# Graph attention layer over edges, followed by feed-forward and mixture-of-experts layers

A Trainium2 kernel in Tile, and a series of changes to it. Each change is traced through the code, then its result is given.

The kernel first loads edge endpoints in blocks of 512 (`T` = 4 slots of 128 partitions), builds the tables `srcT` and `relT` by TensorE transposes, and computes `flag` from the destination order in `df`. It then projects nodes into `kv_d`, `q_d` and `rn_d` in DRAM. One of two attention paths follows: `sorted_edges`, for destinations in ascending order, gathers rows with `srcT` and pipelines score, softmax and weighted sum per block; `any_edges` loops over node blocks and matches edges to nodes with the one-hot tiles `toN` and `toE`. In `sorted_edges` the generator `ffn` is advanced in steps between attention blocks. Tile derives the semaphores between engines from tile accesses, and tags with a fixed number of slots limit how far each stage runs ahead.

## The inputs

The reference program's inputs, by name, type and shape:

~~~text
x: float32 [6250, 256]
src: int32 [206250]
dst: int32 [206250]
edge_attr_64: float32 [206250, 64]
L0_gnn_Wq: float32 [256, 256]
L0_gnn_bq: float32 [256]
L0_gnn_Wk: float32 [256, 256]
L0_gnn_bk: float32 [256]
L0_gnn_Wv: float32 [256, 256]
L0_gnn_bv: float32 [256]
L0_gnn_We: float32 [256, 64]
L0_gnn_Wskip: float32 [256, 256]
L0_gnn_bskip: float32 [256]
L0_gnn_Wbeta: float32 [1, 768]
L0_gnn_ln1_g: float32 [256]
L0_gnn_ln1_b: float32 [256]
L0_gnn_ln2_g: float32 [256]
L0_gnn_ln2_b: float32 [256]
L0_gnn_W1: float32 [1024, 256]
L0_gnn_b1: float32 [1024]
L0_gnn_W2: float32 [256, 1024]
L0_gnn_b2: float32 [256]
L0_ffn_sW1: float32 [256, 256]
L0_ffn_sb1: float32 [256]
L0_ffn_sW2: float32 [256, 128]
L0_ffn_sb2: float32 [128]
L0_ffn_sW3: float32 [128, 256]
L0_ffn_sb3: float32 [256]
L0_ffn_eW1: float32 [4, 256, 128]
L0_ffn_eb1: float32 [4, 128]
L0_ffn_eW2: float32 [4, 128, 64]
L0_ffn_eb2: float32 [4, 64]
L0_ffn_eW3: float32 [4, 64, 256]
L0_ffn_eb3: float32 [4, 256]
L0_ffn_gW: float32 [256, 4]
L0_ffn_gb: float32 [4]
~~~

## The kernel

This version passes the check below. Parts that the changes do not touch are left out, as marked.

~~~python
import math
from contextlib import ExitStack
import concourse.bass as bass
import concourse.tile as tile
from concourse import mybir
from concourse.bass import ds
from concourse.masks import make_identity
from concourse._compat import with_exitstack
F32 = mybir.dt.float32
BF16 = mybir.dt.bfloat16
I32 = mybir.dt.int32
AF = mybir.ActivationFunctionType
ALU = mybir.AluOpType
AX = mybir.AxisListType
D = 256
H = 8
C = D // H
ED = 64
FF = 4 * D
NE = 4
NB = 125
T = 4
BE = 128 * T
NEG = -1.0e30
EPS = 1e-5
W = 8
GQ = 4
XW = 2 * D + ED + H + W
PR = C + ED + 2
KV_COLUMNS = [(0, 0, 512), (512, 512, 128), (768, 640, 64), (640, 704, 128), (832, 832, 192)]
ROWS = ["ln1_g", "ln1_b", "ln2_g", "ln2_b", "b2", "sb3", "wb1", "wb2", "wb3", "gb"]
@with_exitstack
def gnn_moe_layer(ctx: ExitStack, tc: tile.TileContext, a: dict, out: bass.AP):
    nc = tc.nc
    N = a["x"].shape[0]
    B = a["dst"].shape[0]
    NBLK = N // NB
    assert NBLK * NB == N
    PSUM = bass.MemoryType.PSUM
    dram = ctx.enter_context(tc.tile_pool(name="dram", bufs=1, space=bass.MemoryType.DRAM))
    const = ctx.enter_context(tc.tile_pool(name="const", bufs=1))
    kv_d = dram.tile([N, 2 * D], F32, name="kv_d")
    q_d = dram.tile([N + W, 5 * D // 2], F32, name="q_d")
    rn_d = dram.tile([N, 2 * D], F32, name="rn_d")
    at_d = dram.tile([N, D], F32, name="at_d")
    ident = const.tile([128, 128], F32, name="ident")
    make_identity(nc, ident)
    ident_h = const.tile([128, 128], BF16, name="ident_h")
    nc.vector.tensor_copy(ident_h, ident)
    eps = const.tile([128, 1], F32, name="eps")
    nc.vector.memset(eps, EPS)
    def layernorm(pool, dst, src, n):
        st = pool.tile([NB, n, 6], F32, name="ln_st")
        mv = pool.tile([NB, n, 2], F32, name="ln_mv")
        for j in range(n):
            nc.vector.bn_stats(st[:, j, :], src[:, j, :])
        for j in range(n):
            nc.vector.bn_aggr(mv[:, j, :], st[:, j, :])
        rs = pool.tile([NB, n], F32, name="ln_rs")
        nc.scalar.activation(rs, mv[:, :, 1], AF.Sqrt, bias=eps[:NB])
        nc.vector.reciprocal(rs, rs)
        for j in range(n):
            nc.vector.tensor_scalar(dst[:, j, :], src[:, j, :], mv[:, j, 0:1], rs[:, j : j + 1],
                                    op0=ALU.subtract, op1=ALU.mult)
    NT = B * T
    NG = (B + GQ - 1) // GQ
    tab = ctx.enter_context(tc.tile_pool(name="tab", bufs=1))
    srcT = tab.tile([128, B, T], I32, name="srcT")
    relT = tab.tile([128, B, T], BF16, name="relT")
    idq = tab.tile([128, NG], I32, name="idq")
    idp = tab.tile([128, NBLK, 2, 2], I32, name="idp")
    one = tab.tile([128, NBLK], F32, name="one")
    j3 = tab.tile([128, 1], F32, name="j3")
    flag = tab.tile([1, 1], I32, name="flag")
    rel_d = dram.tile([T // 2, B, 2, 128], BF16, name="rel_d")
    S = NT // NBLK
    SLACK = 24
    WIN = S + (NT - S * NBLK) + 2 * SLACK
    PL = SLACK + 1
    NP = PL + max(NT, S * (NBLK - 1) + WIN) + 1
    def tiles_to(b):
        return min(NT, S * b - SLACK + WIN + 1)
    with tc.tile_pool(name="lk", bufs=1) as lk, tc.tile_pool(name="lk2", bufs=2) as lk2, \
            tc.tile_pool(name="lk_ps", bufs=2, space=PSUM) as lkp:
        G = (B + 127) // 128
        F = lk.tile([128, NP], F32, name="F")
        L = lk.tile([128, NP], F32, name="L")
# ... lines 88 to 91 left out
        dm = lk.tile([128, G, 2], F32, name="dm")
        nc.vector.memset(dm, 0.0)
        for g in range(G):
            n = min(128, B - g * 128)
            gs = slice(g * 128, g * 128 + n)
            sdt = lk2.tile([128, 128, 2, T], I32, name="sdt")
            nc.sync.dma_start(sdt[:n], a["sd"][gs])
            df = lk2.tile([128, T, 128], F32, name="df")
            flat = df.rearrange("b t e -> b (t e)")
            nc.vector.tensor_copy(df[:n].rearrange("b t (p s) -> b (t p) s", s=T), sdt[:n, :, 1, :])
            sf = lk2.tile([128, T, 128], F32, name="sf")
            nc.vector.tensor_copy(sf[:n].rearrange("b t (p s) -> b (t p) s", s=T), sdt[:n, :, 0, :])
            rel = lk2.tile([128, T, 128], F32, name="rel")
            nc.vector.tensor_tensor(rel[:n], df[:n], df[:n, :, 0:1].to_broadcast([n, T, 128]), ALU.subtract)
            relb = lk2.tile([128, T, 128], BF16, name="relb")
            nc.vector.tensor_copy(relb[:n], rel[:n])
            nc.scalar.dma_start(rel_d[:, gs].rearrange("u b c e -> b u (c e)"),
                                relb[:n].rearrange("b (u c) e -> b u (c e)", c=2))
            dd = lk2.tile([128, T * 128 - 1], F32, name="dd")
# ... lines 111 to 113 left out
            for t in range(T):
                tp = lkp.tile([128, 2, 128], F32, name="tp")
                nc.tensor.transpose(tp[:, 0, :n], rel[:n, t, :], ident[:n, :n])
                nc.tensor.transpose(tp[:, 1, :n], sf[:n, t, :], ident[:n, :n])
                nc.vector.tensor_copy(relT[:, gs, t], tp[:, 0, :n])
                nc.vector.tensor_copy(srcT[:, gs, t], tp[:, 1, :n])
            for v, e in ((Ft, 0), (Lt, 127)):
                for t in range(T):
                    eb = lk2.tile([128, 128], F32, name="eb")
                    nc.vector.tensor_copy(eb[:n], df[:n, t, e : e + 1].to_broadcast([n, 128]))
                    bc = lkp.tile([128, 128], F32, name="bc")
                    nc.tensor.matmul(bc[:, :n], eb[:n], ident[:n, :n], start=True, stop=True)
                    nc.vector.tensor_copy(v.rearrange("p (b t) -> p b t", t=T)[:, gs, t], bc[:, :n])
        def seen(v, off):
            return bass.AP(v.tensor, v[:, off : off + 1].offset, [v.ap[0], (S, NBLK), (1, 1)])
        d1 = lk.tile([128, NT], F32, name="d1")
        nid = lk.tile([128, NBLK], F32, name="nid")
        nc.gpsimd.iota(nid, pattern=[[NB, NBLK]], base=0, channel_multiplier=1, allow_small_or_imprecise_dtypes=True)
        n0 = lk.tile([128, NBLK], F32, name="n0")
        nc.gpsimd.iota(n0, pattern=[[NB, NBLK]], base=0, channel_multiplier=0, allow_small_or_imprecise_dtypes=True)
        e1 = lk.tile([128, NBLK, 1], F32, name="e1")
# ... lines 135 to 148 left out
        bad = lk.tile([128, len(checks)], F32, name="bad")
        ext = lk.tile([128, len(checks)], F32, name="ext")
# ... lines 151 to 156 left out
        nbad = lk.tile([128, 1], F32, name="nbad")
        nc.vector.tensor_reduce(nbad, bad, AX.X, ALU.add)
        ones = lk.tile([128, 1], F32, name="ones")
        nc.vector.memset(ones, 1.0)
        tot = lkp.tile([1, 1], F32, name="tot", bufs=1)
        nc.tensor.matmul(tot, nbad, ones, start=True, stop=True)
        nc.vector.tensor_scalar(flag, tot, 0.5, None, op0=ALU.is_lt)
        pw = lk.tile([128, 128 // W], F32, name="pw")
        nc.gpsimd.iota(pw, pattern=[[-W, 128 // W]], base=0, channel_multiplier=1, allow_small_or_imprecise_dtypes=True)
        own = lk.tile([128, T // 2, GQ, 2], F32, name="own")
# ... lines 167 to 170 left out
        jrow = lk.tile([128, 1], F32, name="jrow")
        nc.vector.tensor_reduce(jrow, pw, AX.X, ALU.add)
        p3 = lk.tile([128, 2, W], F32, name="p3")
        nc.gpsimd.iota(p3, pattern=[[-32, 2], [-3, W]], base=0, channel_multiplier=1, allow_small_or_imprecise_dtypes=True)
        in3 = lk.tile([128, 2, W], F32, name="in3")
# ... lines 176 to 180 left out
        fp = lk.tile([128, NG * GQ * T], F32, name="fp")
# ... lines 182 to 187 left out
        fq = lk.tile([128, NG], F32, name="fq")
        nc.vector.tensor_reduce(fq, fp.rearrange("p (g s) -> p g s", s=GQ * T), AX.X, ALU.add)
        nc.vector.tensor_scalar(idq, fq, jrow[:, 0:1], None, op0=ALU.add)
        step = lk.tile([128, NP], F32, name="step")
        cum = lk.tile([128, NP], F32, name="cum")
# ... lines 193 to 199 left out
        def near(v, off):
            return bass.AP(v.tensor, v[:, off : off + 1].offset, [v.ap[0], (S, NBLK), (1, WIN - 1)])
        rw = lk.tile([128, NBLK, 2], F32, name="rw")
        hit = lk.tile([128, NBLK, WIN - 1], F32, name="hit")
# ... lines 204 to 213 left out
    with tc.tile_pool(name="p1c", bufs=1) as p1c, tc.tile_pool(name="p1", bufs=3) as p1, \
            tc.tile_pool(name="p1_tr", bufs=2, space=PSUM) as p1_tr, \
            tc.tile_pool(name="p1_mm", bufs=2, space=PSUM) as p1_mm:
        wp = p1c.tile([128, 2, 4 * D], F32, name="wp")
        wsrc = a["wproj"].rearrange("(k p) n -> p k n", p=128)
        bp = p1c.tile([NB, 4 * D], F32, name="bp")
# ... lines 220 to 225 left out
        zq = p1c.tile([W, 5 * D // 2], F32, name="zq")
        nc.vector.memset(zq, 0.0)
        nc.sync.dma_start(q_d[N : N + W, :], zq)
        for b in range(NBLK):
            rows = slice(b * NB, (b + 1) * NB)
            xt = p1.tile([NB, 1, D], F32, name="xt")
            nc.sync.dma_start(xt[:, 0, :], a["x"][rows, :])
            rn = p1.tile([NB, 2, D], F32, name="rn")
            layernorm(p1, rn[:, 1:2, :], xt, 1)
            tp = p1_tr.tile([128, 2, NB], F32, name="tp")
            for k in range(2):
                nc.tensor.transpose(tp[:, k, :], rn[:, 1, k * 128 : (k + 1) * 128], ident[:NB, :NB])
            xT = p1.tile([128, 2, NB], F32, name="xT")
            nc.scalar.copy(xT, tp)
            qs = p1_mm.tile([NB, 2 * D], F32, name="qs")
            kv = p1_mm.tile([NB, 2 * D], F32, name="kv")
# ... lines 242 to 244 left out
            qt = p1.tile([NB, 5 * D // 2], F32, name="qt")
            nc.vector.scalar_tensor_tensor(qt[:, 0:D], qs[:, 0:D], scale, bp[:, 0:D], op0=ALU.mult, op1=ALU.add)
            nc.vector.tensor_tensor(rn[:, 0, :], qs[:, D:], bp[:, D : 2 * D], ALU.add)
            kvt = p1.tile([NB, 2 * D], F32, name="kvt")
# ... lines 249 to 251 left out
            qr = p1.tile([NB, D], F32, name="qr")
# ... lines 253 to 258 left out
    p3c = ctx.enter_context(tc.tile_pool(name="p3c", bufs=1))
    w1 = p3c.tile([128, 2, FF], F32, name="w1")
    nc.sync.dma_start(w1, a["w1T"].rearrange("(k p) n -> p k n", p=128))
    w2 = p3c.tile([128, FF // 128, D], F32, name="w2")
    nc.scalar.dma_start(w2, a["w2T"].rearrange("(k p) n -> p k n", p=128))
    s1w = p3c.tile([128, 2, D], F32, name="s1w")
    nc.sync.dma_start(s1w, a["sW1"].rearrange("(k p) n -> p k n", p=128))
    s2w = p3c.tile([128, 2, 128], F32, name="s2w")
    nc.scalar.dma_start(s2w, a["sW2"].rearrange("(k p) n -> p k n", p=128))
    s3w = p3c.tile([128, D], F32, name="s3w")
    nc.sync.dma_start(s3w, a["sW3"])
    e1w = p3c.tile([128, NE, 2, 128], F32, name="e1w")
    nc.scalar.dma_start(e1w.rearrange("p e k n -> p (e k) n"), a["eW1"].rearrange("e (k p) n -> p (e k) n", p=128))
    e2w = p3c.tile([128, NE, 64], F32, name="e2w")
    nc.sync.dma_start(e2w, a["eW2"].rearrange("e p n -> p e n"))
    e3w = p3c.tile([128, NE // 2, D], F32, name="e3w")
    e3b = p3c.tile([NE + 1, D], F32, name="e3b")
    eb2c = p3c.tile([128, NE // 2], F32, name="eb2c")
# ... lines 277 to 283 left out
    gw = p3c.tile([128, 2, NE], F32, name="gw")
    nc.sync.dma_start(gw, a["gW"].rearrange("(k p) n -> p k n", p=128))
    cols = p3c.tile([128, 19], F32, name="cols")
# ... lines 287 to 289 left out
    for n in ("ln1_g", "ln1_b", "ln2_g", "ln2_b", "b2"):
        row[n] = p3c.tile([NB, D], F32, name=n)
        i = ROWS.index(n) * D
        nc.sync.dma_start(row[n], a["rows"][:, i : i + D].to_broadcast([NB, D]))
    gb = p3c.tile([NB, NE], F32, name="gb")
    i = ROWS.index("gb") * D
    nc.sync.dma_start(gb, a["rows"][:, i : i + NE].to_broadcast([NB, NE]))
    wo = p3c.tile([NB, D], F32, name="wo")
    wr = p3c.tile([NB, D], F32, name="wr")
    with tc.tile_pool(name="wb", bufs=1) as wb:
        wb3 = wb.tile([NB, 3, D], F32, name="wb3")
# ... lines 301 to 304 left out
    below = p3c.tile([NB, NE, NE], F32, name="below")
# ... lines 306 to 308 left out
    def spread(v, n):
        return v.rearrange("p (o d) -> p o d", o=1).to_broadcast([NB, n, v.shape[1]])
    def ffn(b0, p3, bank, attention):
        n = min(2, NBLK - b0)
        M = n * NB
        r0 = b0 * NB
        def rows_of(t):
            return t[r0 : r0 + M, :].rearrange("(j p) d -> p j d", p=NB)
        xt = p3.tile([NB, n, D], F32, name="xt", tag="xt")
        nc.sync.dma_start(xt, rows_of(a["x"]))
        rn = p3.tile([NB, n, 2 * D], F32, name="rn", tag="rn")
        nc.sync.dma_start(rn, rows_of(rn_d))
        at = p3.tile([NB, n, D], F32, name="at", tag="at")
        yield from attention(b0, n, at)
        xr, xn = rn[:, :, 0:D], rn[:, :, D:]
        def work(name, dt=F32):
            return p3.tile([NB, n, D], dt, name=name, tag=name)
        def stats(src):
            st = p3.tile([NB, n, 6], F32, name="ln_st", tag="ln_st")
            mv = p3.tile([NB, n, 2], F32, name="ln_mv", tag="ln_mv")
            for j in range(n):
                nc.vector.bn_stats(st[:, j, :], src[:, j, :])
            for j in range(n):
                nc.vector.bn_aggr(mv[:, j, :], st[:, j, :])
            rs = p3.tile([NB, n], F32, name="ln_rs", tag="ln_rs")
            nc.scalar.activation(rs, mv[:, :, 1], AF.Ln, bias=eps[:NB])
            nc.scalar.activation(rs, rs, AF.Exp, scale=-0.5)
            return mv, rs
        def normal(dst, src, mv, rs):
            for j in range(n):
                nc.vector.tensor_scalar(dst[:, j, :], src[:, j, :], mv[:, j, 0:1], rs[:, j : j + 1],
                                        op0=ALU.subtract, op1=ALU.mult)
        t0 = work("t0")
# ... lines 342 to 346 left out
        beta = p3.tile([NB, n], F32, name="beta", tag="beta")
# ... lines 348 to 351 left out
        nc.vector.reciprocal(beta, beta)
        df = work("t1")
        nc.vector.tensor_tensor(df, xr, at, ALU.subtract)
        y0 = work("t0")
        for j in range(n):
            nc.vector.scalar_tensor_tensor(y0[:, j, :], df[:, j, :], beta[:, j : j + 1], at[:, j, :],
                                           op0=ALU.mult, op1=ALU.add)
        yield
# ... lines 360 to 367 left out
        def transposed(v, name):
            tp = bank([128, 2, M])
            for j in range(n):
                for k in range(2):
                    nc.tensor.transpose(tp[:, k, j * NB : (j + 1) * NB],
                                        v[:, j, k * 128 : (k + 1) * 128], ident[:NB, :NB])
            vT = p3.tile([128, 2, M], F32, name=name, tag="yT")
            nc.scalar.copy(vT, tp)
            return vT
        yT = transposed(y, "yT")
        yield
        h1 = p3.tile([128, FF // 128, M], F32, name="h1", tag="h1")
# ... lines 380 to 385 left out
        tc.keep_in_program_order(nc.scalar.preload_act_table_set("natural_log_exp_and_others"))
# ... lines 387 to 418 left out
        def small(name, shape=(NE,)):
            return p3.tile([NB, n, *shape], F32, name=name, tag=name)
        def per(v):
            return v.rearrange("p (n o) -> p n o", o=1).to_broadcast([NB, n, NE])
        gt = small("gt")
        nc.vector.tensor_tensor(gt, lg, spread(gb, n), ALU.add)
        top = p3.tile([NB, n], F32, name="top", tag="top")
        nc.vector.tensor_reduce(top, gt, AX.X, ALU.max)
        nc.vector.tensor_tensor(gt, gt, per(top), ALU.subtract)
        nc.scalar.activation(gt, gt, AF.Exp)
        def dense(dst, parts, bias):
            ps = bank([128, M])
            for r, pairs in parts:
                for i, (wt, v) in enumerate(pairs):
                    nc.tensor.matmul(ps[r], wt, v, start=(i == 0), stop=(i == len(pairs) - 1))
            nc.scalar.activation(dst, ps, AF.Relu, bias=bias)
        every = slice(0, 128)
        s1 = p3.tile([128, 2, M], F32, name="s1", tag="s1")
# ... lines 437 to 440 left out
        tot = p3.tile([NB, n], F32, name="tot", tag="tot")
# ... lines 442 to 446 left out
        e1 = p3.tile([128, NE, M], F32, name="e1", tag="h1")
# ... lines 448 to 466 left out
        tot2 = p3.tile([NB, n], F32, name="tot2", tag="tot2")
# ... lines 468 to 470 left out
        wx = p3.tile([NB, n, NE, 64], F32, name="wx", tag="wx")
        nc.scalar.copy(wx, w[:, :, :NE].rearrange("p n (e o) -> p n e o", o=1).to_broadcast([NB, n, NE, 64]))
        s2 = p3.tile([128, M], F32, name="s2", tag="s2")
        dense(s2, [(every, [(s2w[:, k, :], s1[:, k, :]) for k in range(2)])], sb2c)
        yield
        e2 = p3.tile([128, NE // 2, M], F32, name="e2", tag="e2")
# ... lines 477 to 489 left out
        wT = p3.tile([NE + 1, M], F32, name="wT", tag="wT")
# ... lines 491 to 502 left out
    def sorted_edges(ctx):
        own = ExitStack()
        part_d = dram.tile([2 * W * NT, H // 2 * PR], F32, name="part_d")
        fc = ctx.enter_context(tc.tile_pool(name="fc", bufs=1))
        ft = own.enter_context(tc.tile_pool(name="ft", bufs=1))
        wez = fc.tile([128, H // 2, 2 * ED], F32, name="wez")
        nc.vector.memset(wez, 0.0)
        wst = ft.tile([ED, D], F32, name="wst")
        nc.sync.dma_start(wst, a["weT"])
        web = fc.tile([128, H // 2, 2 * C], F32, name="web")
# ... lines 513 to 516 left out
        K = ED + H + W
        v1 = ft.tile([128, H], F32, name="v1")
        nc.gpsimd.iota(v1, pattern=[[1, H]], base=ED, channel_multiplier=-1, allow_small_or_imprecise_dtypes=True)
        nc.vector.tensor_scalar(v1, v1, 0.0, None, op0=ALU.is_equal)
        v2 = ft.tile([128, W], F32, name="v2")
        nc.gpsimd.iota(v2, pattern=[[1, W]], base=ED + H, channel_multiplier=-1, allow_small_or_imprecise_dtypes=True)
        nc.vector.tensor_scalar(v2, v2, 0.0, NEG, op0=ALU.is_equal, op1=ALU.mult)
        iw = fc.tile([128, W], F32, name="iw")
        nc.gpsimd.iota(iw, pattern=[[1, W]], base=0, channel_multiplier=0, allow_small_or_imprecise_dtypes=True)
        WS = [fc.tile([K, T * GQ, 2, W, 4], F32, name=f"ws{i}") for i in range(2)]
# ... lines 527 to 532 left out
        hv = ft.tile([128, 32, 4], F32, name="hv")
        nc.gpsimd.iota(hv, pattern=[[-4, 32], [-1, 4]], base=0, channel_multiplier=1, allow_small_or_imprecise_dtypes=True)
        nc.vector.tensor_scalar(hv, hv, 0.0, None, op0=ALU.is_equal)
        hm = ft.tile([128, 4], F32, name="hm")
        nc.vector.tensor_reduce(hm, hv.rearrange("p g h -> p h g"), AX.X, ALU.add)
        hmc = fc.tile([128, 4, C], F32, name="hmc")
        nc.vector.tensor_copy(hmc, hm.rearrange("p (h o) -> p h o", o=1).to_broadcast([128, 4, C]))
        with tc.tile_pool(name="fw_ps", bufs=1, space=PSUM) as fwp:
            for k in range(2):
                tp = fwp.tile([128, ED], F32, name="tp")
# ... lines 543 to 547 left out
        with tc.tile_pool(name="fd", bufs=3, space=bass.MemoryType.DRAM) as fd, tc.tile_pool(name="fg", bufs=2) as fg, \
                tc.tile_pool(name="fg1", bufs=1) as fg1, \
                tc.tile_pool(name="fx", bufs=5) as fx, tc.tile_pool(name="fw", bufs=2) as fw, \
                tc.tile_pool(name="fo", bufs=4) as fo, \
                tc.tile_pool(name="fm", bufs=1) as fm, tc.tile_pool(name="p3", bufs=1) as p3, \
                tc.tile_pool(name="f_q", bufs=2, space=PSUM) as f_q, \
                tc.tile_pool(name="f_m", bufs=2, space=PSUM) as f_m, \
                tc.tile_pool(name="f_o", bufs=1, space=PSUM) as f_o, \
                tc.tile_pool(name="f_g", bufs=3, space=PSUM) as f_g:
            groups = {}
            state = {}
            def bank(shape):
                return f_g.tile(shape, F32, name="gp", tag="gp")
            def group(g):
                n = min(GQ, B - g * GQ)
                qq = fg1.tile([128, 5 * D // 2], F32, name="qq")
                nc.gpsimd.indirect_dma_start(out=qq, out_offset=None, in_=q_d,
                                             in_offset=bass.IndirectOffsetOnAxis(ap=idq[:, g : g + 1], axis=0))
                yield
                qs = fd.tile([128, 3 * D], BF16, name="qs")
                nc.sync.dma_start(qs, qq[:, D:].bitcast(BF16))
                rb = fg1.tile([64, GQ * 2, 128], BF16, name="rb")
# ... lines 570 to 576 left out
                qT = fg1.tile([128, 2, 128], F32, name="qT")
                nc.scalar.copy(qT, tp)
                yield
                qw = fg.tile([64, GQ * 2, D], BF16, name="qw")
# ... lines 581 to 583 left out
                oh = fg.tile([64, GQ * 2, 128], BF16, name="oh")
# ... lines 585 to 592 left out
                for i in range(2):
                    nc.scalar.copy(ws[:ED].rearrange("p m g w (j i) -> p i (m g w j)", i=2)[:, i, :],
                                   ps[i * ED : (i + 1) * ED].rearrange("p m g w j -> p (m g w j)"))
                groups[g] = (qw, oh, ws)
            def load(i):
                X = fx.tile([128, T * XW], F32, name="X")
                X3 = X.rearrange("p (t w) -> p t w", w=XW)
                for t in range(T):
                    nc.gpsimd.indirect_dma_start(out=X3[:, t, : 2 * D], out_offset=None, in_=kv_d,
                                                 in_offset=bass.IndirectOffsetOnAxis(ap=srcT[:, i, t : t + 1], axis=0))
                nc.sync.dma_start(X3[:, :, 2 * D : 2 * D + ED],
                                  a["edge"][i].rearrange("(t p) s d -> (p s) t d", t=T))
                state[i] = [X, X3]
            def score(i):
                X, X3 = state[i]
                qw, oh, ws = groups[i // GQ]
                q = i % GQ
                prod = fw.tile([128, T, D], F32, name="prod")
                qgs = [f_q.tile([128, 2, D], F32, name="qg") for _ in range(T // 2)]
                for c in range(2):
                    for u in range(T // 2):
                        rows = slice(32 * u, 32 * u + 3 * W)
                        nc.tensor.matmul(qgs[u][:, c, :], oh[rows, 2 * q + c, :], qw[rows, 2 * q + c, :], start=True, stop=True)
                nc.vector.tensor_tensor(
                    X3[:, :, XW - W :], relT[:, i, :].rearrange("p (t o) -> p t o", o=1).to_broadcast([128, T, W]),
                    iw.rearrange("p (o w) -> p o w", o=1).to_broadcast([128, T, W]), ALU.not_equal)
                for u in range(T // 2):
                    k = X3[:, 2 * u : 2 * u + 2, 0 : 2 * D - D // 2].rearrange("p t (s c) -> p t s c", s=2)[:, :, :, 0 : D // 2]
                    nc.vector.tensor_tensor(prod[:, 2 * u : 2 * u + 2, :].rearrange("p t (s c) -> p t s c", s=2),
                                            qgs[u].rearrange("p t (s c) -> p t s c", s=2), k, ALU.mult)
                nc.vector.tensor_reduce(X3[:, :, 2 * D + ED : 2 * D + ED + H],
                                        prod.rearrange("p t (h c) -> p t h c", c=C), AX.X, ALU.add)
            def turn(i):
                X, X3 = state[i]
                xp = f_m.tile([128, T, 128], F32, name="m", tag="m")
                for t in range(T):
                    nc.tensor.transpose(xp[:K, t, :], X3[:, t, 2 * D :], ident)
                xT = fw.tile([K, T, 128], F32, name="xT")
                nc.scalar.copy(xT, xp[:K])
                state[i].append(xT)
            def rows(i):
                X, X3, xT = state[i]
                ws = groups[i // GQ][2]
                q = i % GQ
                sp = f_m.tile([128, T // 2, 128], F32, name="m", tag="m")
                for t in range(T):
                    nc.tensor.matmul(sp[(t % 2) * 64 : (t % 2 + 1) * 64, t // 2, :],
                                     ws[:, t // 2 * 2 * GQ + 2 * q + t % 2].rearrange("k g w h -> k (g w h)"),
                                     xT[:, t, :], start=True, stop=True)
                os = fo.tile([128, T // 2, PR], F32, name="os")
                nc.vector.tensor_reduce(os[:, :, PR - 1], sp, AX.X, ALU.max, negate=True)
                state[i] = [X3, os, sp]
            def weigh(i):
                X3, os, sp = state[i]
                P = fw.tile([128, T // 2, 128], F32, name="P")
                for u in range(T // 2):
                    nc.scalar.activation(P[:, u, :], sp[:, u, :], AF.Exp, bias=os[:, u, PR - 1 : PR],
                                         accum_out=os[:, u, PR - 2 : PR - 1])
                state[i] = [X3, os, P]
            def turn_back(i):
                X3, os, P = state[i]
                pp = f_m.tile([128, T // 2, 128], F32, name="m", tag="m")
                for u in range(T // 2):
                    nc.tensor.transpose(pp[:, u, :], P[:, u, :], ident)
                pT = fw.tile([128, T // 2, 128], F32, name="pT")
                nc.scalar.copy(pT, pp)
                state[i] = [X3, os, pT]
            def gather(i):
                X3, os, pT = state[i]
                op = f_o.tile([128, T // 2, 4 * C + ED], F32, name="o")
                for u in range(T // 2):
                    for r in range(4):
                        t, half = 2 * u + r // 2, r % 2
                        c0, cs = ((2, 3), (6, 1))[half]
                        v = X3[:, t, c0 * 64 : c0 * 64 + 64]
                        va = bass.AP(v.tensor, v.offset, [v.ap[0], (cs * 64, 3), (1, 64)])
                        nc.tensor.matmul(op[32 * r : 32 * (r + 1), u, :].rearrange("p (s c) -> p s c", s=3),
                                         pT[:, u, 32 * r : 32 * (r + 1)], va, start=True, stop=True)
                state[i] = [os, op]
            def keep(i):
                os, op = state.pop(i)
                ov = fw.tile([128, T // 2, 4, C], F32, name="ov")
                nc.vector.tensor_tensor(ov, op[:, :, : 4 * C].rearrange("p u (h c) -> p u h c", c=C),
                                        hmc.rearrange("p (o h) c -> p o h c", o=1).to_broadcast([128, T // 2, 4, C]), ALU.mult)
                nc.scalar.copy(os[:, :, C : C + ED], op[:, :, 4 * C :])
                nc.vector.tensor_reduce(os[:, :, 0:C], ov.rearrange("p u h c -> p u c h"), AX.X, ALU.add)
                nc.sync.dma_start(part_d[2 * W * T * i : 2 * W * T * (i + 1)]
                                  .rearrange("(u r) (h w) -> (r h) u w", u=T // 2, w=PR), os)
            def merge(b0, n, at):
                for j in range(n):
                    A = fm.tile([NB, 2, H * PR], F32, name="A", tag="A")
# ... lines 684 to 695 left out
                    nm = fm.tile([NB, H], F32, name="nm", tag="nm")
                    nc.vector.tensor_tensor(nm, A4[:, 0, :, PR - 1], A4[:, 1, :, PR - 1], ALU.min)
                    w = fm.tile([NB, 2, H], F32, name="w", tag="w")
# ... lines 699 to 702 left out
                    ws = fm.tile([NB, 2, H], F32, name="ws", tag="ws")
                    nc.vector.tensor_tensor(ws, w, A4[:, :, :, PR - 2], ALU.mult)
                    den = fm.tile([NB, H], F32, name="den", tag="den")
# ... lines 706 to 709 left out
                    ov = fm.tile([NB, 2, H, C], F32, name="ov", tag="ov2")
                    oa = fm.tile([NB, 2, H, ED], F32, name="oa", tag="oa")
# ... lines 712 to 724 left out
                    oT = fm.tile([128, H // 2, NB], F32, name="oT", tag="oT")
# ... lines 726 to 734 left out
            def follow(i):
                for b0 in range(0, NBLK, 2):
                    b = min(b0 + 1, NBLK - 1)
                    if (tiles_to(b) - 1) // T == i:
                        nodes.append(ffn(b0, p3, bank, merge))
            def advance(n):
                while n and nodes:
                    if next(nodes[0], nodes) is nodes:
                        nodes.pop(0)
                    else:
                        n -= 1
            AHEAD = 4
# ... lines 747 to 774 left out
    def any_edges(ctx):
        gen = ctx.enter_context(tc.tile_pool(name="gen", bufs=1))
        bounds = gen.tile([1, 2, NBLK], I32, name="bounds")
        nodes = gen.tile([128, NBLK, 2], F32, name="nodes")
        with tc.tile_pool(name="rng", bufs=1) as rng, tc.tile_pool(name="rng_ps", bufs=1, space=PSUM) as rps:
            G = (B + 127) // 128
            FAR = float(2 * B + 2)
            dmin = rng.tile([128, G], F32, name="dmin")
            dmax = rng.tile([128, G], F32, name="dmax")
            nc.vector.memset(dmin, 1.0e9)
            nc.vector.memset(dmax, -1.0e9)
            for g in range(G):
                n = min(128, B - g * 128)
                dt = rng.tile([128, BE], I32, name="dt", bufs=2)
# ... lines 789 to 795 left out
            first = rng.tile([128, NBLK], F32, name="first")
            nc.vector.tensor_copy(first, nodes[:, :, 1])
            last = rng.tile([128, NBLK], F32, name="last")
            nc.vector.tensor_scalar(last, first, float(NB - 1), None, op0=ALU.add)
            num = rng.tile([128, G], F32, name="num")
            nc.gpsimd.iota(num, pattern=[[128, G]], base=0, channel_multiplier=1,
                           allow_small_or_imprecise_dtypes=True)
            num_f = rng.tile([128, G], F32, name="num_f")
            nc.vector.tensor_scalar(num_f, num, FAR, None, op0=ALU.subtract)
            num_1 = rng.tile([128, G], F32, name="num_1")
            nc.vector.tensor_scalar(num_1, num, 1.0, None, op0=ALU.add)
            lo = rng.tile([128, NBLK], F32, name="lo")
            hi = rng.tile([128, NBLK], F32, name="hi")
            nc.vector.memset(lo, FAR)
            nc.vector.memset(hi, 0.0)
            for g in range(G):
                gs = slice(g, g + 1)
                ge = rng.tile([128, NBLK], F32, name="ge", bufs=2)
                nc.vector.tensor_scalar(ge, last, dmin[:, gs], None, op0=ALU.is_ge)
                hit = rng.tile([128, NBLK], F32, name="hit", bufs=2)
                nc.vector.scalar_tensor_tensor(hit, first, dmax[:, gs], ge, op0=ALU.is_le, op1=ALU.mult)
                cand = rng.tile([128, NBLK], F32, name="cand", bufs=2)
# ... lines 818 to 820 left out
            lh = rng.tile([NBLK, 2], F32, name="lh")
            for i, (v, op) in enumerate(((lo, ALU.min), (hi, ALU.max))):
                tp = rps.tile([NBLK, 128], F32, name="tp")
                nc.tensor.transpose(tp, v, ident)
                nc.vector.tensor_reduce(lh[:, i : i + 1], tp, AX.X, op)
            row = rng.tile([1, 2, NBLK], F32, name="row")
            for i in range(2):
                tp = rps.tile([1, NBLK], F32, name="tr")
# ... lines 829 to 833 left out
        with tc.tile_pool(name="p2c", bufs=1) as p2c, tc.tile_pool(name="p2l", bufs=2) as p2l, \
                tc.tile_pool(name="p2", bufs=2) as p2, \
                tc.tile_pool(name="ps_eq", bufs=2, space=PSUM) as ps_eq, \
                tc.tile_pool(name="ps_mx", bufs=2, space=PSUM) as ps_mx, \
                tc.tile_pool(name="ps_1", bufs=1, space=PSUM) as ps_1:
            we = p2c.tile([ED, D], F32, name="we")
            nc.sync.dma_start(we, a["weT"])
            sel = p2c.tile([2 * H, H, NB], BF16, name="sel")
            sf = p2c.tile([2 * H, H], F32, name="sf")
            nc.vector.tensor_tensor(sf, ident[: 2 * H, 0:H], ident[: 2 * H, H : 2 * H], ALU.add)
            nc.vector.tensor_copy(sel, sf.rearrange("p (h o) -> p h o", o=1).to_broadcast([2 * H, H, NB]))
            iota = p2c.tile([128, NB], F32, name="iota")
            nc.gpsimd.iota(iota, pattern=[[1, NB]], base=0, channel_multiplier=0,
                           allow_small_or_imprecise_dtypes=True)
            qb = p2c.tile([NB, D], F32, name="qb")
            blk = p2c.tile([128, 2], F32, name="blk")
            ids = p2c.tile([128, NB], F32, name="ids")
            m = p2c.tile([NB, H], F32, name="m")
            acc = p2c.tile([NB, H, C + 1], F32, name="acc")
            with tc.For_i(0, NBLK, 1) as b:
                lo_b = nc.values_load(bounds[0:1, 0, ds(b, 1)], min_val=0, max_val=B - 1)
                n_b = nc.values_load(bounds[0:1, 1, ds(b, 1)], min_val=0, max_val=B)
                nc.sync.dma_start(qb, q_d[ds(b * NB, NB), 0:D])
                nc.vector.tensor_copy(blk, nodes[:, ds(b, 1), :].rearrange("p o t -> p (o t)"))
                nc.vector.tensor_scalar(ids, iota, blk[:, 1:2], None, op0=ALU.add)
                nc.vector.memset(m, NEG)
                nc.vector.memset(acc, 0.0)
                def load(pipe, iv):
                    i = nc.s_assert_within(lo_b + iv, 0, B - 1)
                    sd = pipe.intermediate_tile([128, 2, T], I32, name="sd")
                    ea = pipe.intermediate_tile([128, T, ED], F32, name="ea")
                    dr = pipe.intermediate_tile([NB, BE], I32, name="dr")
                    kv = pipe.intermediate_tile([128, T, 2, D], F32, name="kv")
                    nc.sync.dma_start(sd, a["sd"][ds(i, 1)].rearrange("o p s t -> (o p) s t"))
                    nc.scalar.dma_start(dr, a["dst"][ds(i, 1), :].to_broadcast([NB, BE]))
                    nc.sync.dma_start(ea, a["edge"][ds(i, 1)].rearrange("o p t d -> (o p) t d"))
                    for t in range(T):
                        nc.gpsimd.indirect_dma_start(
                            out=kv[:, t].rearrange("p s d -> p (s d)"), out_offset=None, in_=kv_d,
                            in_offset=bass.IndirectOffsetOnAxis(ap=sd[:, 0, t : t + 1], axis=0))
                    return sd, ea, dr, kv
                def score(pipe, iv, loaded):
                    sd, ea, dr, kv = loaded
                    toN = pipe.intermediate_tile([NB, T, 128], F32, name="toN")
                    nc.vector.tensor_scalar(toN, dr.rearrange("n (e t) -> n t e", t=T), blk[:NB, 0:1], None,
                                            op0=ALU.is_equal)
                    off = pipe.intermediate_tile([NB, T * 128], BF16, name="off")
                    nc.vector.tensor_scalar(off, toN.rearrange("n t e -> n (t e)"), 1.0, -NEG,
                                            op0=ALU.subtract, op1=ALU.mult)
                    dc = p2.tile([128, T], F32, name="dc")
                    nc.vector.tensor_copy(dc, sd[:, 1, :])
                    toE = pipe.intermediate_tile([128, T, NB], F32, name="toE")
                    nc.vector.tensor_tensor(
                        toE, ids.rearrange("p (o n) -> p o n", o=1).to_broadcast([128, T, NB]),
                        dc.rearrange("p (t o) -> p t o", o=1).to_broadcast([128, T, NB]), ALU.is_equal)
                    aT_ps = ps_1.tile([ED, T, 128], F32, name="aT_ps")
                    for t in range(T):
                        nc.tensor.transpose(aT_ps[:, t, :], ea[:, t, :], ident)
                    aT = p2.tile([ED, T, 128], F32, name="aT")
                    nc.scalar.copy(aT, aT_ps)
                    e_sb = p2.tile([128, T, D], F32, name="e_sb")
                    prod = p2.tile([128, T, D], F32, name="prod")
                    for t in range(T):
                        eq = ps_eq.tile([128, 2, D], F32, name="eq")
                        nc.tensor.matmul(eq[:, 0, :], aT[:, t, :], we, start=True, stop=True)
                        nc.tensor.matmul(eq[:, 1, :], toN[:, t, :], qb, start=True, stop=True)
                        nc.scalar.copy(e_sb[:, t, :], eq[:, 0, :])
                        ke = p2.tile([128, D], F32, name="ke")
                        kt = kv[:, t].rearrange("p s d -> p (s d)")[:, 0 : 3 * D // 2]
                        nc.vector.tensor_tensor(ke.rearrange("p (s c) -> p s c", s=2),
                                                kt.rearrange("p (s c) -> p s c", s=2)[:, :, 0 : D // 2],
                                                e_sb[:, t, :].rearrange("p (s c) -> p s c", s=2), ALU.add)
                        nc.vector.tensor_tensor(prod[:, t, :], eq[:, 1, :], ke, ALU.mult)
                    al = pipe.intermediate_tile([128, T, H], F32, name="al")
                    nc.vector.tensor_reduce(al.rearrange("p t h -> p (t h)"),
                                            prod.rearrange("p t (h c) -> p (t h) c", c=C), AX.X, ALU.add)
                    ve = pipe.intermediate_tile([128, T, D], F32, name="ve")
                    kvf = kv.rearrange("p t s d -> p t (s d)")
                    for i, v0, n in ((2, 0, 64), (5, 64, 64), (6, 128, 128)):
                        nc.gpsimd.tensor_tensor(ve[:, :, v0 : v0 + n], kvf[:, :, i * 64 : i * 64 + n],
                                                e_sb[:, :, v0 : v0 + n], ALU.add)
                    return toN, off, toE, al, ve
                def attend(pipe, iv, scored):
                    toN, off, toE, al, ve = scored
                    split = p2.tile([128, T, 2, H], BF16, name="split")
                    nc.vector.tensor_copy(split[:, :, 0, :], al)
                    nc.vector.tensor_tensor(split[:, :, 1, :], al, split[:, :, 0, :], ALU.subtract)
                    alT_ps = ps_1.tile([2 * H, T, 128], BF16, name="alT_ps")
                    for t in range(T):
                        nc.tensor.transpose(alT_ps[:, t, :], split[:, t].rearrange("p s h -> p (s h)"), ident_h)
                    alT = p2.tile([2 * H, T * 128], BF16, name="alT")
                    nc.scalar.copy(alT, alT_ps.rearrange("p t e -> p (t e)"))
                    mn = p2.tile([NB, H], F32, name="mn")
                    for h in range(H):
                        mx = ps_mx.tile([NB, T * 128], F32, name="mx")
                        nc.tensor.matmul(mx, sel[:, h, :], alT, start=True, stop=True)
                        junk = p2.tile([NB, T * 128], BF16, name="junk")
                        nc.vector.tensor_tensor_reduce(junk, mx, off, 1.0, m[:, h : h + 1], ALU.add, ALU.max,
                                                       mn[:, h : h + 1])
                    c = p2.tile([NB, H], F32, name="c")
# ... lines 934 to 936 left out
                    me = ps_1.tile([128, T, H], F32, name="me")
                    for t in range(T):
                        nc.tensor.matmul(me[:, t, :], toN[:, t, :], mn, start=True, stop=True)
                    sh = p2.tile([128, T, H], F32, name="sh")
                    nc.vector.tensor_tensor(sh, al, me, ALU.subtract)
                    wv = p2.tile([128, T * H, C + 1], F32, name="wv")
# ... lines 943 to 945 left out
                    ag = ps_1.tile([NB, H * (C + 1)], F32, name="ag")
# ... lines 947 to 953 left out
                den = p2.tile([NB, H], F32, name="den")
                nc.vector.tensor_scalar(den, acc[:, :, C], 1e-16, None, op0=ALU.add)
                nc.vector.reciprocal(den, den)
                at = p2.tile([NB, H, C], F32, name="at")
# ... lines 958 to 960 left out
        def fetch(b0, n, at):
            nc.sync.dma_start(at, at_d[b0 * NB : (b0 + n) * NB, :].rearrange("(j p) d -> p j d", p=NB))
            yield
        with tc.tile_pool(name="p3", bufs=2) as p3, tc.tile_pool(name="p3_ps", bufs=3, space=PSUM) as p3_ps:
            def bank(shape):
                return p3_ps.tile(shape, F32, name="gp", tag="gp")
# ... lines 967 to 975 left out
def kernel(**inputs):
    import numpy as np
    import concourse.bacc as bacc
    from concourse.bass_utils import run_bass_kernel_spmd as run
    v = {k: np.asarray(x) for k, x in inputs.items()}
    gnn = {k[len("L0_gnn_"):]: x for k, x in v.items() if k.startswith("L0_gnn_")}
    ffn = {k[len("L0_ffn_"):]: x for k, x in v.items() if k.startswith("L0_ffn_")}
    N, E = v["x"].shape[0], v["src"].shape[0]
    B = -(-E // BE)
    src = np.zeros(B * BE, v["src"].dtype)
    src[:E] = v["src"]
    dst = np.full(B * BE, N, v["dst"].dtype)
    dst[:E] = v["dst"]
    edge = np.zeros((B * BE, ED), v["edge_attr_64"].dtype)
    edge[:E] = v["edge_attr_64"]
    eb2 = np.zeros((128, NE), ffn["eb2"].dtype)
    eb2[:64] = ffn["eb2"].T
    wb = gnn["Wbeta"][0]
    rows = {**gnn, **ffn, "wb1": wb[:D], "wb2": wb[D : 2 * D], "wb3": wb[2 * D :]}
    arrays = {
        "x": v["x"],
        "sd": np.stack([src.reshape(B, 128, T), dst.reshape(B, 128, T)], axis=2),
        "dst": dst.reshape(B, BE),
        "edge": edge.reshape(B, 128, T, ED),
        "wproj": np.concatenate([gnn[k].T for k in ("Wq", "Wskip", "Wk", "Wv")], axis=1),
        "bproj": np.concatenate([gnn[k] for k in ("bq", "bskip", "bk", "bv")])[None],
        "weT": gnn["We"].T,
        "w1T": gnn["W1"].T,
        "w2T": gnn["W2"].T,
        "sW1": ffn["sW1"], "sW2": ffn["sW2"], "sW3": ffn["sW3"],
        "eW1": ffn["eW1"], "eW2": ffn["eW2"],
        "eW3b": np.concatenate([ffn["eW3"], ffn["eb3"][:, None, :]], axis=1),
        "gW": ffn["gW"],
        "cols": np.concatenate([gnn["b1"].reshape(8, 128).T, ffn["sb1"].reshape(2, 128).T,
                                ffn["sb2"].reshape(1, 128).T, ffn["eb1"].T, eb2], axis=1),
        "rows": np.concatenate([rows[k] for k in ROWS])[None],
    }
    arrays = {k: np.ascontiguousarray(x) for k, x in arrays.items()}
    nc = bacc.Bacc("TRN2", target_bir_lowering=False, num_devices=1)
    aps = {k: nc.dram_tensor(f"in_{k}_dram", x.shape, mybir.dt.from_np(x.dtype), kind="ExternalInput").ap()
           for k, x in arrays.items()}
    out = nc.dram_tensor("out_0_dram", (N, D), F32, kind="ExternalOutput").ap()
# ... lines 1018 to 1022 left out
~~~

## The check

Each version is built for the chip and then run in the instruction-level simulator with its race detector on. The run must end, and the outputs must be finite and agree with the reference within bounds. A version can fail by a data race (a PSUM bank conflict among them), a semaphore race, a deadlock, NaN or inf, wrong values, a read of memory that it has not written, or a refusal by the build. The simulator fills memory that was never written with NaN and refuses most reads of bytes that still belong to an earlier tile. Tile gives a tile its slot at its first write; tiles of one tag take their slots in the order in which the code first writes them, while other ready work may be reordered; a deadlock over slots is found when the kernel is built.

## Change 1, to the kernel above

~~~diff
--- before.py
+++ after.py
@@ -94,13 +94,13 @@
         for g in range(G):
             n = min(128, B - g * 128)
             gs = slice(g * 128, g * 128 + n)
-            sdt = lk2.tile([128, 128, 2, T], I32, name="sdt")
-            nc.sync.dma_start(sdt[:n], a["sd"][gs])
             df = lk2.tile([128, T, 128], F32, name="df")
+            sf = lk2.tile([128, T, 128], F32, name="sf")
             flat = df.rearrange("b t e -> b (t e)")
-            nc.vector.tensor_copy(df[:n].rearrange("b t (p s) -> b (t p) s", s=T), sdt[:n, :, 1, :])
-            sf = lk2.tile([128, T, 128], F32, name="sf")
-            nc.vector.tensor_copy(sf[:n].rearrange("b t (p s) -> b (t p) s", s=T), sdt[:n, :, 0, :])
+            for v, k in ((df, "dst"), (sf, "src")):
+                vi = lk2.tile([128, T * 128], I32, name=k, tag=k)
+                nc.sync.dma_start(vi[:n], a[k][gs])
+                nc.vector.tensor_copy(v[:n].rearrange("b t e -> b (t e)"), vi[:n])
             rel = lk2.tile([128, T, 128], F32, name="rel")
             nc.vector.tensor_tensor(rel[:n], df[:n], df[:n, :, 0:1].to_broadcast([n, T, 128]), ALU.subtract)
             relb = lk2.tile([128, T, 128], BF16, name="relb")
@@ -383,6 +383,8 @@
                 nc.tensor.matmul(ps, w1[:, k, f * 128 : (f + 1) * 128], yT[:, k, :],
                                  start=(k == 0), stop=(k == 1))
             nc.scalar.activation(h1[:, f, :], ps, AF.Gelu, bias=b1c[:, f : f + 1])
+            if f % 3 == 2:
+                yield
         tc.keep_in_program_order(nc.scalar.preload_act_table_set("natural_log_exp_and_others"))
         nc.vector.tensor_tensor(y, y, spread(row["b2"], n), ALU.add)
         nc.vector.tensor_tensor(xt, xt, spread(row["ln2_b"], n), ALU.add)
@@ -875,7 +877,7 @@
                 def score(pipe, iv, loaded):
                     sd, ea, dr, kv = loaded
                     toN = pipe.intermediate_tile([NB, T, 128], F32, name="toN")
-                    nc.vector.tensor_scalar(toN, dr.rearrange("n (e t) -> n t e", t=T), blk[:NB, 0:1], None,
+                    nc.vector.tensor_scalar(toN, dr.rearrange("n (t e) -> n t e", t=T), blk[:NB, 0:1], None,
                                             op0=ALU.is_equal)
                     off = pipe.intermediate_tile([NB, T * 128], BF16, name="off")
                     nc.vector.tensor_scalar(off, toN.rearrange("n t e -> n (t e)"), 1.0, -NEG,
@@ -994,9 +996,10 @@
     rows = {**gnn, **ffn, "wb1": wb[:D], "wb2": wb[D : 2 * D], "wb3": wb[2 * D :]}
     arrays = {
         "x": v["x"],
-        "sd": np.stack([src.reshape(B, 128, T), dst.reshape(B, 128, T)], axis=2),
+        "sd": np.stack([ids.reshape(B, T, 128).transpose(0, 2, 1) for ids in (src, dst)], axis=2),
+        "src": src.reshape(B, BE),
         "dst": dst.reshape(B, BE),
-        "edge": edge.reshape(B, 128, T, ED),
+        "edge": edge.reshape(B, T, 128, ED).transpose(0, 2, 1, 3),
         "wproj": np.concatenate([gnn[k].T for k in ("Wq", "Wskip", "Wk", "Wv")], axis=1),
         "bproj": np.concatenate([gnn[k] for k in ("bq", "bskip", "bk", "bv")])[None],
         "weT": gnn["We"].T,
~~~

The change stores `sd` and `edge` on the host with edge `t*128 + p` at partition `p`, fills `df` and `sf` from flat `dst` and `src`, reindexes `toN`, and adds yields in `ffn`'s Gelu loop. Two things are to be checked: whether `load` puts into `X3` the features of the edges that `srcT` gathers, and whether `h1` and the `bank` tiles stay valid across the yields.

`load` still applies `"(t p) s d -> (p s) t d"`: row `32*t + p`, slot `s` of the host array goes to partition `4*p + s`, slot `t`. The host array now holds edge `128*s + 32*t + p` there. `srcT` comes from flat `src` through `sf` and a transpose, so `srcT[e, i, t]` is the source of edge `128*t + e`. Partition 1, slot 0 gathers the row for edge 1 and receives the features of edge 128; the indices agree at 2 of 512 places. `df` holds the same natural order as in the kernel, so a destination-sorted stream keeps its `flag` and runs `sorted_edges`. There `turn` carries the features into the scores, and `gather` reads them as column block 8.

The Gelu loop has 8 steps and yields after `f` = 2 and 5. Each `ps` is read by its Gelu activation before the yield. The next tile of tag "h1" is `e1` of the same generator, and `advance` steps only `nodes[0]` until it ends. That place holds, but the attention uses mispaired features.

Verdict: it gives wrong values.

Result: the version gave wrong values.

~~~text
output 0 (6250, 256): relative error 1.328e-01 (under 2e-2 is asked for); farthest at (5979, 226): 0.1025896668434143 for -2.3857505321502686
~~~

## Change 2, to the kernel above

~~~diff
--- before.py
+++ after.py
@@ -94,13 +94,13 @@
         for g in range(G):
             n = min(128, B - g * 128)
             gs = slice(g * 128, g * 128 + n)
-            sdt = lk2.tile([128, 128, 2, T], I32, name="sdt")
-            nc.sync.dma_start(sdt[:n], a["sd"][gs])
             df = lk2.tile([128, T, 128], F32, name="df")
+            sf = lk2.tile([128, T, 128], F32, name="sf")
             flat = df.rearrange("b t e -> b (t e)")
-            nc.vector.tensor_copy(df[:n].rearrange("b t (p s) -> b (t p) s", s=T), sdt[:n, :, 1, :])
-            sf = lk2.tile([128, T, 128], F32, name="sf")
-            nc.vector.tensor_copy(sf[:n].rearrange("b t (p s) -> b (t p) s", s=T), sdt[:n, :, 0, :])
+            for v, k in ((df, "dst"), (sf, "src")):
+                vi = lk2.tile([128, T * 128], I32, name=k, tag=k)
+                nc.sync.dma_start(vi[:n], a[k][gs])
+                nc.vector.tensor_copy(v[:n].rearrange("b t e -> b (t e)"), vi[:n])
             rel = lk2.tile([128, T, 128], F32, name="rel")
             nc.vector.tensor_tensor(rel[:n], df[:n], df[:n, :, 0:1].to_broadcast([n, T, 128]), ALU.subtract)
             relb = lk2.tile([128, T, 128], BF16, name="relb")
@@ -600,8 +600,7 @@
                 for t in range(T):
                     nc.gpsimd.indirect_dma_start(out=X3[:, t, : 2 * D], out_offset=None, in_=kv_d,
                                                  in_offset=bass.IndirectOffsetOnAxis(ap=srcT[:, i, t : t + 1], axis=0))
-                nc.sync.dma_start(X3[:, :, 2 * D : 2 * D + ED],
-                                  a["edge"][i].rearrange("(t p) s d -> (p s) t d", t=T))
+                nc.sync.dma_start(X3[:, :, 2 * D : 2 * D + ED], a["edge"][i])
                 state[i] = [X, X3]
             def score(i):
                 X, X3 = state[i]
@@ -875,7 +874,7 @@
                 def score(pipe, iv, loaded):
                     sd, ea, dr, kv = loaded
                     toN = pipe.intermediate_tile([NB, T, 128], F32, name="toN")
-                    nc.vector.tensor_scalar(toN, dr.rearrange("n (e t) -> n t e", t=T), blk[:NB, 0:1], None,
+                    nc.vector.tensor_scalar(toN, dr.rearrange("n (t e) -> n t e", t=T), blk[:NB, 0:1], None,
                                             op0=ALU.is_equal)
                     off = pipe.intermediate_tile([NB, T * 128], BF16, name="off")
                     nc.vector.tensor_scalar(off, toN.rearrange("n t e -> n (t e)"), 1.0, -NEG,
@@ -994,9 +993,10 @@
     rows = {**gnn, **ffn, "wb1": wb[:D], "wb2": wb[D : 2 * D], "wb3": wb[2 * D :]}
     arrays = {
         "x": v["x"],
-        "sd": np.stack([src.reshape(B, 128, T), dst.reshape(B, 128, T)], axis=2),
+        "sd": np.stack([ids.reshape(B, T, 128).transpose(0, 2, 1) for ids in (src, dst)], axis=2),
+        "src": src.reshape(B, BE),
         "dst": dst.reshape(B, BE),
-        "edge": edge.reshape(B, 128, T, ED),
+        "edge": edge.reshape(B, T, 128, ED).transpose(0, 2, 1, 3),
         "wproj": np.concatenate([gnn[k].T for k in ("Wq", "Wskip", "Wk", "Wv")], axis=1),
         "bproj": np.concatenate([gnn[k] for k in ("bq", "bskip", "bk", "bv")])[None],
         "weT": gnn["We"].T,
~~~

The change stores `sd` and `edge` on the host with edge `t*128 + p` at partition `p`, fills `df` and `sf` from flat `dst` and `src`, and adapts the `edge` read and `toN`. Two things are to be checked: whether `X3` pairs each edge's features with the row `srcT` gathers, and whether `toN`, `toE`, `ea` and `kv` agree on edge order in `any_edges`.

On the host, `edge.reshape(B, T, 128, ED).transpose(0, 2, 1, 3)` puts edge `128*t + p` at partition `p`, slot `t`, and `load` copies it unchanged into `X3[p, t]`. `vi` holds 512 flat ids per block, copied to `b (t e)`, so `sf[b, t, e]` is the source of edge `128*t + e`. The transpose of `sf[:n, t, :]` puts that value at `srcT[e, b, t]`. Features and gathered row therefore name the same edge. `df` is filled in the same order, so `rel` and `relT` follow it too. Tags "dst" and "src" take 2 KiB per partition per slot each, together the 4 KiB of `sdt`.

In `any_edges`, `sd` and `ea` hold edge `128*t + p` at partition `p`, slot `t`; `kv` is gathered by `sd[:, 0, t : t + 1]`, and `toE` uses `sd[:, 1, :]`. The pattern `"n (t e) -> n t e"` makes `toN[n, t, e]` test `dr[n, 128*t + e]`. `off` and `alT` are both flattened as `(t e)`. All of them agree on every edge.

Verdict: it passes the check.

Result: the version passed the check.

## Change 3, on top of change 2

This one passes the check and is taken as given; a later change starts from it.

~~~diff
--- before.py
+++ after.py
@@ -94,13 +94,13 @@
         for g in range(G):
             n = min(128, B - g * 128)
             gs = slice(g * 128, g * 128 + n)
+            sdt = lk2.tile([128, 128, 2, T], I32, name="sdt")
+            nc.sync.dma_start(sdt[:n], a["sd"][gs])
             df = lk2.tile([128, T, 128], F32, name="df")
+            flat = df.rearrange("b t e -> b (t e)")
+            nc.vector.tensor_copy(df[:n].rearrange("b t (p s) -> b (t p) s", s=T), sdt[:n, :, 1, :])
             sf = lk2.tile([128, T, 128], F32, name="sf")
-            flat = df.rearrange("b t e -> b (t e)")
-            for v, k in ((df, "dst"), (sf, "src")):
-                vi = lk2.tile([128, T * 128], I32, name=k, tag=k)
-                nc.sync.dma_start(vi[:n], a[k][gs])
-                nc.vector.tensor_copy(v[:n].rearrange("b t e -> b (t e)"), vi[:n])
+            nc.vector.tensor_copy(sf[:n].rearrange("b t (p s) -> b (t p) s", s=T), sdt[:n, :, 0, :])
             rel = lk2.tile([128, T, 128], F32, name="rel")
             nc.vector.tensor_tensor(rel[:n], df[:n], df[:n, :, 0:1].to_broadcast([n, T, 128]), ALU.subtract)
             relb = lk2.tile([128, T, 128], BF16, name="relb")
@@ -383,6 +383,8 @@
                 nc.tensor.matmul(ps, w1[:, k, f * 128 : (f + 1) * 128], yT[:, k, :],
                                  start=(k == 0), stop=(k == 1))
             nc.scalar.activation(h1[:, f, :], ps, AF.Gelu, bias=b1c[:, f : f + 1])
+            if f % 3 == 2:
+                yield
         tc.keep_in_program_order(nc.scalar.preload_act_table_set("natural_log_exp_and_others"))
         nc.vector.tensor_tensor(y, y, spread(row["b2"], n), ALU.add)
         nc.vector.tensor_tensor(xt, xt, spread(row["ln2_b"], n), ALU.add)
~~~

## Change 4, on top of change 3

~~~diff
--- before.py
+++ after.py
@@ -383,8 +383,6 @@
                 nc.tensor.matmul(ps, w1[:, k, f * 128 : (f + 1) * 128], yT[:, k, :],
                                  start=(k == 0), stop=(k == 1))
             nc.scalar.activation(h1[:, f, :], ps, AF.Gelu, bias=b1c[:, f : f + 1])
-            if f % 3 == 2:
-                yield
         tc.keep_in_program_order(nc.scalar.preload_act_table_set("natural_log_exp_and_others"))
         nc.vector.tensor_tensor(y, y, spread(row["b2"], n), ALU.add)
         nc.vector.tensor_tensor(xt, xt, spread(row["ln2_b"], n), ALU.add)
~~~

The change removes the conditional yield from `ffn`'s Gelu loop, so all of `h1` is issued in one step of the generator. Two things are to be checked: whether `advance` and the slots of `bank` and `h1` work with the longer step, and whether the path that `flag` selects, given `df` filled from `sdt`, pairs each edge's endpoints with its own features.

`advance` lowers `n` once per yield and pops `nodes[0]` when it ends, so a step of any length keeps its loop going. One step now issues all `FF // 128` = 8 slices. Each `ps` is consumed by its own Gelu activation, which needs only `ps`, `b1c` and its slice of `h1`, so no `ps` waits on a later one. `h1` is one tile, and the tag's next tile, `e1`, is created further on in the same generator. No circle over slots forms.

`df[b, t, 4*p + s]` comes from `sdt` row `32*t + p`, slot `s`, which is edge `128*s + 32*t + p`. Flat positions 0 to 4 hold edges 0, 128, 256, 384 and 1. Ascending destinations fall back between the last two unless edges 1 to 384 share one node. `dd` has 511 columns, one per neighbouring pair, so `flag` becomes 0 and `any_edges` runs. It ignores `srcT`: `sd`, `ea`, `kv` and `toE` hold edge `128*t + p`, and `toN` reads `dr` as `(t e)`, the same edge. Endpoints and features stay paired.

Verdict: it passes the check.

Result: the version passed the check.

## Change 5, to the kernel above

~~~diff
--- before.py
+++ after.py
@@ -600,8 +600,7 @@
                 for t in range(T):
                     nc.gpsimd.indirect_dma_start(out=X3[:, t, : 2 * D], out_offset=None, in_=kv_d,
                                                  in_offset=bass.IndirectOffsetOnAxis(ap=srcT[:, i, t : t + 1], axis=0))
-                nc.sync.dma_start(X3[:, :, 2 * D : 2 * D + ED],
-                                  a["edge"][i].rearrange("(t p) s d -> (p s) t d", t=T))
+                nc.sync.dma_start(X3[:, :, 2 * D : 2 * D + ED], a["edge"][i])
                 state[i] = [X, X3]
             def score(i):
                 X, X3 = state[i]
~~~

The change makes `load` in `sorted_edges` copy `a["edge"][i]` into `X3` directly, without the rearrangement of partitions and slots. Two things are to be checked: whether each partition and slot of `X3` receives the features of the edge whose row `srcT` gathers there, and whether the shape of `a["edge"][i]` matches the destination slice dimension by dimension.

The host array `edge.reshape(B, 128, T, ED)` holds edge `4*p + t` at partition `p`, slot `t`, and the direct copy leaves it there in `X3`. `srcT` follows a different order: `sf` is filled through `"b t (p s) -> b (t p) s"`, which restores natural order, and the transpose puts the source of edge `128*t + p` at `srcT[p, i, t]`. Partition 1, slot 0 therefore gathers the row for edge 1 and holds the features of edge 4. `4*p + t` equals `128*t + p` only at (0, 0) and (127, 3), so 510 of 512 places are mispaired.

The shapes agree: `a["edge"][i]` is 128 by 4 by 64, and `X3[:, :, 2 * D : 2 * D + ED]` is too, so nothing is refused. `df` and `flag` are untouched, so destination-sorted edges still run `sorted_edges`. `turn` transposes the wrong features into `xT` for the scores, and `gather` sums them as column block 8, which `keep` copies into `os`. The softmax weights are computed with other edges' features, and the summed features are those of other edges.

Verdict: it gives wrong values.

Result: the version gave wrong values.

~~~text
output 0 (6250, 256): relative error 1.328e-01 (under 2e-2 is asked for); farthest at (1629, 236): 3.604496717453003 for 0.9439952373504639
~~~

## Change 6, to the kernel above

~~~diff
--- before.py
+++ after.py
@@ -994,9 +994,10 @@
     rows = {**gnn, **ffn, "wb1": wb[:D], "wb2": wb[D : 2 * D], "wb3": wb[2 * D :]}
     arrays = {
         "x": v["x"],
-        "sd": np.stack([src.reshape(B, 128, T), dst.reshape(B, 128, T)], axis=2),
+        "sd": np.stack([ids.reshape(B, T, 128).transpose(0, 2, 1) for ids in (src, dst)], axis=2),
+        "src": src.reshape(B, BE),
         "dst": dst.reshape(B, BE),
-        "edge": edge.reshape(B, 128, T, ED),
+        "edge": edge.reshape(B, T, 128, ED).transpose(0, 2, 1, 3),
         "wproj": np.concatenate([gnn[k].T for k in ("Wq", "Wskip", "Wk", "Wv")], axis=1),
         "bproj": np.concatenate([gnn[k] for k in ("bq", "bskip", "bk", "bv")])[None],
         "weT": gnn["We"].T,
~~~

The change reorders the host arrays `sd` and `edge` so that partition `p`, slot `t` holds edge `t*128 + p`, and adds a flat `src` input; device code is unchanged. Two things are to be checked: whether the order `df` receives from `sdt` makes `flag` select a path that handles it, and whether `toN`, built from `dr`, matches `toE`, built from `sd`, edge by edge.

The device code fills `df[b, t, 4*p + s]` from `sdt` row `32*t + p`, slot `s`, which now holds edge `128*s + 32*t + p`. Flat positions 0 to 4 carry edges 0, 128, 256, 384 and 1. For ascending destinations the value falls between the last two unless edges 1 to 384 share one node. `dd` has 511 columns, one per neighbouring pair of `flat`, so `flag` becomes 0 and `any_edges` runs, the path meant for any order.

There `sd` and `ea` hold edge `128*t + p` at partition `p`, slot `t`, and `toE`, `kv`, `al` and `ve` follow them. The array `dst` keeps its flat order, and `dr.rearrange("n (e t) -> n t e", t=T)` makes `toN[n, t, e]` test edge `4*e + t`. At `t` = 0, `e` = 1, `toN` names edge 4 and `toE` edge 1; they agree at 2 of 512 places. `eq[:, 1, :]` thus holds the query of edge 4's node and multiplies `ke` of edge 1, and `off` masks the maximum by the wrong edges. The attention is wrong.

Verdict: it gives wrong values.

Result: the version gave wrong values.

~~~text
output 0 (6250, 256): relative error 1.190e-01 (under 2e-2 is asked for); farthest at (207, 79): 1.7749842405319214 for -0.700583279132843
~~~
